# A change to a kernel

A Trainium2 kernel in raw Bass for eight cores. Each change is traced through the code before it is run; then its result is given, and at the end why.

## The inputs

From the reference program:

~~~python
kernel_name = 'mk_sandwich_d1_jaxref_2048_b9476f'
def setup_inputs(seed: int = 0):
    np.random.seed(seed)
    _w = jnp.asarray
    def _L0_attn_setup():
        import jax, jax.numpy as jnp
        import numpy as np
        EMBED_DIM = 2048
        NUM_Q_HEADS = 16
        NUM_KV_HEADS = 4
        HEAD_DIM = EMBED_DIM // NUM_Q_HEADS
        MAX_POS = 4096
        BASE_THETA = 10000.0
        def _precompute_rope(head_dim, base_theta, context_length):
            k = np.arange(0, head_dim, 2)[:head_dim // 2].astype(np.float32)
            inv_freq = 1.0 / base_theta ** (k / head_dim)
            positions = np.arange(context_length, dtype=np.float32)
            angles = positions[:, None] * inv_freq[None, :]
            angles = np.concatenate([angles, angles], axis=-1)
            return (jnp.asarray(np.cos(angles)), jnp.asarray(np.sin(angles)))
        def _apply_rope(x, cos, sin):
            S = x.shape[2]
            H = x.shape[3]
            x1 = x[..., :H // 2]
            x2 = x[..., H // 2:]
            c = cos[:S][None, None, :, :]
            s = sin[:S][None, None, :, :]
            rotated = jnp.concatenate([-x2, x1], axis=-1)
            return (x * c + rotated * s).astype(x.dtype)
        key = jax.random.key(seed)
        kx, kq, kk, kv, ko = jax.random.split(key, 5)
        B, S, D = (2, 2048, EMBED_DIM)
        kv_dim = HEAD_DIM * NUM_KV_HEADS
        std = 0.02
        return {'x': jax.random.normal(kx, (B, S, D), dtype=jnp.float32), 'Wq': jax.random.normal(kq, (D, D), dtype=jnp.float32) * std, 'Wk': jax.random.normal(kk, (kv_dim, D), dtype=jnp.float32) * std, 'Wv': jax.random.normal(kv, (kv_dim, D), dtype=jnp.float32) * std, 'Wo': jax.random.normal(ko, (D, D), dtype=jnp.float32) * std}
    _L0_attn_in = _L0_attn_setup()
    def _L0_ffn_setup():
        import jax, jax.numpy as jnp
        import numpy as np
        EPS = 1e-08
        def _quantize(w):
            gamma = jnp.mean(jnp.abs(w))
            return jnp.clip(jnp.round(w / (gamma + EPS)), -1.0, 1.0)
        def _bitlinear(x, w):
            return jnp.matmul(x, _quantize(w).T)
        key = jax.random.key(seed)
        k1, k2, k3, k4 = jax.random.split(key, 4)
        d, h = (2048, 5632)
        x = jax.random.normal(k1, (4, 2048, d), dtype=jnp.float32)
        w1 = jax.random.normal(k2, (h, d), dtype=jnp.float32)
        w2 = jax.random.normal(k3, (h, d), dtype=jnp.float32)
        w3 = jax.random.normal(k4, (d, h), dtype=jnp.float32)
        return {'x': x, 'w1': w1, 'w2': w2, 'w3': w3}
    _L0_ffn_in = _L0_ffn_setup()
    _d = {
        "L0_attn_x": _L0_attn_in["x"],
        "L0_attn_Wq": _L0_attn_in["Wq"],
        "L0_attn_Wk": _L0_attn_in["Wk"],
        "L0_attn_Wv": _L0_attn_in["Wv"],
        "L0_attn_Wo": _L0_attn_in["Wo"],
        "L0_ffn_w1": _L0_ffn_in["w1"],
        "L0_ffn_w2": _L0_ffn_in["w2"],
        "L0_ffn_w3": _L0_ffn_in["w3"],
    }
    _x0 = _d["L0_attn_x"]
    _d["L0_attn_x"] = jax.random.normal(jax.random.fold_in(jax.random.key(seed), 1), (16, 2048, 2048), dtype=_x0.dtype)
    del _x0
    return _d
~~~

## The kernel

This version passes the check below. Parts that the changes do not touch are left out, as marked.

~~~python
import math
from contextlib import ExitStack
import numpy as np
import ml_dtypes
import concourse.bass as bass
import concourse.mybir as mybir
from concourse.bass_utils import run_bass_kernel_spmd
F32 = mybir.dt.float32
BF16 = mybir.dt.bfloat16
F16 = mybir.dt.float16
F8 = mybir.dt.float8e4
AF = mybir.ActivationFunctionType
ALU = mybir.AluOpType
AX = mybir.AxisListType
N_CORES = 8
P = 128
NB, S, D, HD, NQ, NKV, HF = 2, 2048, 2048, 128, 16, 4, 5632
KV = NKV * HD
GRP = NQ // NKV
TT = S // P
DC = D // P
NT = NB * TT
NST = 4
HP = HF // P // 2
HH = HF // 2
NU3 = 4 * HP
SCALE = 1.0 / math.sqrt(HD)
CSHIFT = 30.0
EPS = 1e-5
QEPS = 1e-8
KB = 1024
STEPS = [(h, qg) for h in range(NQ) for qg in range(4)]
NSTEP = len(STEPS)
PAIRS = []
FIRST = []
for _s, (_h, _qg) in enumerate(STEPS):
    FIRST.append(len(PAIRS))
    PAIRS += [(_s, "off", 2 * _j) for _j in range(2 * _qg)]
    PAIRS += [(_s, "da", 4 * _qg), (_s, "db", 4 * _qg + 2)]
NPAIR = len(PAIRS)
FIRST.append(NPAIR)
PAIR_COLS = {"off": 1024, "da": 896, "db": 384}
ATT_RING = 6
PRODS = [(1, 0), (6, 1), (7, 2), (5, 3), (2, 0), (4, 2), (3, 3)]
LHS = {1: 4, 2: 5, 3: 3, 4: 6, 5: 2, 6: 0, 7: 1}
RHS = {1: 4, 2: 5, 3: 6, 4: 3, 5: 0, 6: 1, 7: 2}
NU = 2 * HP
NGU = 2 * NU
NG = NGU // 2
G_AT = [[i for i in range(NG) if i * 60 // NG == st] for st in range(NSTEP)]
G_UP_TO = [sum(len(x) for x in G_AT[:st + 1]) for st in range(NSTEP)]
THR_AT = {31: 0, 61: 1}
EARLY_AT = {(62, 2): (TT, 0), (62, 4): (TT, 1), (63, 1): (TT + 1, 0), (63, 4): (TT + 1, 1)}
P_LATE = 12
Q_FIRST = [(mat, p, half) for p in range(P_LATE) for mat in range(2) for half in range(2)]
Q_LATE = [(mat, p, half) for p in range(P_LATE, HP) for mat in range(2) for half in range(2)]
QD_UNITS = Q_FIRST[1::3]
QA_UNITS = [u for i, u in enumerate(Q_FIRST) if i % 3 != 1]
assert len(QD_UNITS) == NQ and len(QA_UNITS) == 2 * NQ
SIGNS_AFTER = [(0, 1), (1, 2), (1, 3), (1, 4)]
Q_INNER = [{}, {2: 2, 3: 5}, {3: 3, 4: 3, 5: 3}, {3: 2, 4: 2, 5: 2, 6: 2, 7: 2}]
class Sem:
    def __init__(self, nc, stack, name, step=1):
        self.h = stack.enter_context(nc.semaphore(name))
        self.step = step
    def up(self):
        return self.h, self.step
    def ge(self, k):
        assert k > 0
        return self.h, k * self.step
class Mem:
    def __init__(self, nc, stack, ins, out):
        self.ins, self.out = ins, out
        self.ps = stack.enter_context(nc.psum_tensor("PS", [P, 4096], F32))
        self.lo = 20480
        self.hi = nc.SBUF_PARTITION_SIZE_BYTES - 32
        self.arena = nc.alloc_sbuf_tensor_at("ARENA", [P, self.hi - self.lo], mybir.dt.uint8, offset=self.lo)
        def dt(name, shape, dtype):
            return nc.dram_tensor(name, shape, dtype, kind="Internal").ap()
        self.wo_h = dt("wo_h", [DC, P, D], BF16)
        self.oT_h = dt("oT_h", [NB, NQ, P, S], BF16)
        self.y_h = dt("y_h", [NT * P, D], F32)
        self.xT_h = dt("xT_h", [NST, 2, 2, P, 8, 512], F16)
        self.wv_h = dt("wv_h", [2, HP, 2, P, 7 * 512], F8)
        self.w3v_h = dt("w3v_h", [2, 7, P, HP, 512], F8)
        self.hv_h = dt("hv_h", [NST, 7, 4, P, HP, P], F16)
        self.f_h = dt("f_h", [NT * P, 1024], F32)
        self.thr_h = dt("thr_h", [4, 1], F32)
        o = 0
        self.ident = self.sb(o, [P, P], BF16)
        self.ident16 = self.sb(o + 256, [P, P], F16)
        self.mask = self.sb(o + 512, [P, P], BF16)
        o = 768
        self.c_eps = self.sb(o, [P, 1], F32)
        self.c_eps16 = self.sb(o + 4, [P, 1], F32)
        self.c_ncs = self.sb(o + 8, [P, 1], F32)
        self.c_zero = self.sb(o + 12, [P, 1], F32)
        self.thr = self.sb(o + 16, [P, 4], F32)
        self.nthr = self.sb(o + 32, [P, 4], F32)
        self.gs = self.sb(o + 48, [P, 4], F32)
        self.gsum = self.sb(o + 64, [1, 8], F32)
        self.rec = [self.sb(o + 96 + 16 * i, [P, 4], F32) for i in range(2)]
        self.bn = [self.sb(o + 128 + 96 * i, [P, 4, 6], F32) for i in range(4)]
        self.mv = [self.sb(o + 512 + 8 * i, [P, 2], F32) for i in range(4)]
        self.lnv = [self.sb(o + 544 + 4 * i, [P, 1], F32) for i in range(4)]
        self.rstd = [self.sb(o + 560 + 4 * i, [P, 1], F32) for i in range(4)]
        self.nmr = [self.sb(o + 576 + 4 * i, [P, 1], F32) for i in range(2)]
        o = 1536
        self.gpart = self.sb(o, [P, NGU], F32)
        self.gpart3 = self.sb(o + 4 * NGU, [P, NU3], F32)
        o = 2304
        self.cos = self.sb(o, [P, S], F16)
        self.ssin = self.sb(o + 4 * KB, [P, S], F16)
        a0 = o + 8 * KB
        self.ln1T = self.sb(a0, [P, DC, S], F16)
        o = a0 + 64 * KB
        self.kT = self.sb(o, [P, NKV, S], BF16)
        self.vaug = self.sb(o + 16 * KB, [P, NKV, TT, HD + 1], BF16)
        o += 16 * KB + 16512
        self.qT = [self.sb(o + 4 * KB * i, [P, S], BF16) for i in range(2)]
        self.wq = [self.sb(o + 8 * KB + 4 * KB * i, [P, DC, P], BF16) for i in range(2)]
        self.att = [self.sb(o + 16 * KB + 2 * KB * i, [P, 1024], BF16) for i in range(ATT_RING)]
        self.onrm = [self.sb(o + 28 * KB + KB * i, [P, 4, P], BF16) for i in range(2)]
        self.oTs = [self.sb(o + 30 * KB + KB * i, [P, 512], BF16) for i in range(2)]
        self.rtmp = self.sb(o + 32 * KB, [P, 512], BF16)
        o += 33 * KB
        bg = o
        self.wk = self.sb(bg, [P, NKV, DC, HD], BF16)
        self.wv = self.sb(bg + 16 * KB, [P, DC, KV], BF16)
        self.sga = [self.sb(bg + 8 * KB * i, [P, 2048], F16) for i in range(2)]
        self.sgc = [self.sb(bg + 4 * KB + 8 * KB * i, [P, 2048], F16) for i in range(2)]
        self.var = [self.sb(bg + 16 * KB + 8 * KB * i, [P, 8, 512], F16) for i in range(2)]
        o += 32 * KB
        xo = o
        self.xa = [self.sb(xo + i, [P, D], F32) for i in (0, 8 * KB, 24 * KB)]
        self.rawd = [self.sb(xo + 16 * KB, [P, 2048], F32), self.xa[2]]
        self.ln1 = [self.sb(xo + 16 * KB + 4 * KB * i, [P, D], F16) for i in range(2)]
        self.wo = self.sb(a0, [P, DC, D], BF16)
        o = a0 + 64 * KB
        self.oTl = [self.sb(o + 8 * KB * i, [P, NQ, 256], BF16) for i in range(2)]
        self.yp = self.sb(o + 16 * KB, [P, D], F32)
        self.ys = [self.sb(o + 24 * KB + 8 * KB * i, [P, D], F32) for i in range(2)]
        self.xst = [self.sb(x, [P, DC, 256], F16) for x in (o + 48 * KB + 256, o + 40 * KB)]
        self.oTl0 = self.sb(o + 24 * KB + 16512, [P, NQ, 256], BF16)
        o3 = a0 + 120 * KB + 512
        o4 = a0 + 160 * KB + 512
        assert o4 <= xo
        at0 = [o3, o3 + 8 * KB, o3 + 16 * KB, a0, o3 + 24 * KB, o3 + 32 * KB, a0 + 8 * KB]
        at1 = [a0 + 80 * KB + 8 * KB * i for i in range(5)] + [o4, o4 + 8 * KB]
        self.xv = [[self.sb(x, [P, 8, 512], F16) for x in at] for at in (at0, at1)]
        self.wr = [self.sb(x, [P, 2, 7, 4, P], F8) for x in (xo + 24 * KB, a0 + 64 * KB, a0 + 72 * KB)]
        self.varu = self.sb(a0 + 16 * KB, [P, 8, 512], F16)
        o = a0 + 24 * KB
        self.p1 = self.sb(o, [P, 512], F32)
        self.p7 = self.sb(o + 2 * KB, [P, 512], F32)
        self.u = self.sb(o + 4 * KB, [P, 512], F32)
        self.w = self.sb(o + 6 * KB, [P, 512], F32)
        self.hst = self.sb(o + 8 * KB, [P, 8, 4, 2, P], F16)
        self.c1 = self.sb(o + 24 * KB, [P, 3, 512], F32)
        self.c2 = self.sb(o + 30 * KB, [P, 3, 512], F32)
        self.sig = self.sb(o + 36 * KB, [P, 512], F32)
        self.ru = [self.sb(o4 + 8 * KB * i, [P, 2048], F32) for i in range(2)]
        o = o4 + 16 * KB
        self.raw3 = [self.sb(o + 4 * KB * i, [P, 1024], F32) for i in range(2)]
        o = 2304
        self.sgu = [self.sb(o + 4 * KB * i, [P, 2048], F16) for i in range(2)]
        self.sg3a = self.sb(o, [P, 1024], F16)
        self.sg3c = self.sb(o + 2 * KB, [P, 1024], F16)
        self.var3 = self.sb(o + 4 * KB, [P, 8, 256], F16)
        d0 = 2304
        wat = {4: d0, 1: d0 + 11 * KB, 2: o3, 0: o3 + 11 * KB, 5: o3 + 22 * KB,
               3: d0 + 24 * KB, 6: d0 + 35 * KB}
        self.w3 = [self.sb(wat[i], [P, HP, 512], F8) for i in range(7)]
        hs = 5632
        hat = [o3 + 33 * KB, o4 + 16 * KB, xo + 24 * KB]
        o = d0 + 46 * KB
        hat += [o + hs * i for i in range(8)]
        o += hs * 8
        self.hr = [self.sb(x, [P, HP, P], F16) for x in hat]
        self.fb = [self.sb(o + 8 * KB * i, [P, 2, 1024], F32) for i in range(2)]
        self.gb = [self.sb(o + 16 * KB + 4 * KB * i, [P, 1024], F32) for i in range(2)]
# ... lines 182 to 200 left out
    def f(self, bank, width=512):
        return self.ps[:, bank * 512:bank * 512 + width]
    def h(self, bank, dtype, width):
        return self.ps[:].bitcast(dtype)[:, bank * 1024:bank * 1024 + width]
class Sems:
    def __init__(self, nc, stack):
        def one(name, step=1):
            return Sem(nc, stack, name, step)
# ... lines 209 to 290 left out
def kv_index(b, tq, g):
    return (b * 4 + tq) * 4 + g
def rope_done_k(b, tq, g):
    return 4 * (b * 80 + tq * 4 + g + 1)
def rope_done_q(b, h, qg):
    return 4 * (b * 80 + 16 + h * 4 + qg + 1)
def q_index(b, h, qg):
    return b * 64 + h * 4 + qg
NQU = NST * HP
NHR = 11
def kv_order(b, tq):
    if b == 0 and tq == 0:
        return [("K", g) for g in range(NKV)] + [("V", g) for g in range(NKV)]
    return [(k, g) for g in range(NKV) for k in ("K", "V")]
UV_SLOT = {4: 0, 2: 1, 6: 2, 5: 3, 0: 4, 1: 5, 3: 6}
def late_job(q, slot):
    if 1 <= q <= 4:
        return 3 * (q - 1) + slot
    i = 12 + 2 * (q - 5) + slot // 2
    return i if slot != 1 and q >= 5 and i < len(Q_LATE) else None
def gamma_job(q, slot):
    i = 3 * (q - 19) + slot
    return i if 0 <= i < NU3 else None
def quant_job(q, slot):
    i = 3 * (q - 52) + slot
    return i if 0 <= i < NU3 else None
THR3_AT = 49
W3_AT = NQU - 6
def d_token(i):
    return (i // 4) * 1024 + (i % 4) * P
def sync_program(e, m, s):
    ins = m.ins
    def x_tile(t):
        if t >= 3:
            e.wait_ge(*s.l1n.ge(t - 2))
        b, i = divmod(t, TT)
        if t == TT:
            e.wait_ge(*s.ga.ge(NG))
            e.wait_ge(*s.gd.ge(NG))
        e.dma_start(m.xa[t % 3][:], ins["x"][b, i * P:(i + 1) * P, :]).then_inc(*s.ld_xa[t % 3].up())
# ... lines 331 to 336 left out
    for b in range(NB):
        for st, (h, qg) in enumerate(STEPS):
            n = b * NSTEP + st
            if b == 0 and st == NSTEP - 4:
                for t in range(TT, TT + 3):
                    x_tile(t)
            e.wait_ge(*s.oc.ge(n + 1))
            e.dma_start(m.oT_h[b, h, :, qg * 512:(qg + 1) * 512], m.oTs[n % 2][:]).then_inc(*s.st_o[n % 2].up())
            if b == 0 and st >= NSTEP - 3:
                x_tile(TT + 3 + st - (NSTEP - 3))
            if b == 1 and st == NSTEP - 5:
                e.wait_ge(*s.qp.ge(2 * 64))
                e.wait_ge(*s.st_o[0].ge(NSTEP // 2))
                e.wait_ge(*s.st_o[1].ge(NSTEP // 2))
                e.dma_start(m.oTl0[:], m.oT_h[0, :, :, 0:256].rearrange("h p t -> p h t")).then_inc(*s.ld_o0.up())
                e.wait_ge(*s.wo_c.ge(DC))
# ... lines 353 to 359 left out
    def o_load(k):
        b, i = divmod(k, 8)
        if k >= 3:
            e.wait_ge(*s.wop.ge(4 * 2 * (k - 1)))
        e.dma_start(m.oTl[k % 2][:], m.oT_h[b, :, :, i * 256:(i + 1) * 256].rearrange("h p t -> p h t")
                    ).then_inc(*s.ld_o[k % 2].up())
    def xr_load(g):
        b, i = divmod(g, TT)
        if g >= 2:
            e.wait_ge(*s.yv.ge(4 * (g - 1)))
        e.dma_start(m.xa[g % 2][:], ins["x"][b, i * P:(i + 1) * P, :]).then_inc(*s.ld_xr[g % 2].up())
    def y_keep(g):
        e.wait_ge(*s.ya.ge(g + 1))
        e.dma_start(m.y_h[g * P:(g + 1) * P, :], m.ys[g % 2][:]).then_inc(*s.st_y[g % 2].up())
    def x_store(g):
        st, th, c0 = g // 8, g % 8 // 4, (g - 1) % 4 * P
        k = g // 2
        e.wait_ge(*s.ev3.ge(2 * (g + 1)))
        for kh in range(2):
            e.dma_start(m.xT_h[st, kh, th, :, :, c0:c0 + 256], m.xst[k % 2][:, 8 * kh:8 * kh + 8, :]
                        ).then_inc(*s.st_x[k % 2].up())
    e.wait_ge(*s.sqa.ge(2 * NQ))
    xr_load(0)
    xr_load(1)
    e.wait_ge(*s.av.ge(2 * NPAIR))
    o_load(1)
    o_load(2)
    e.wait_ge(*s.st_o[0].ge(NSTEP))
    e.wait_ge(*s.st_o[1].ge(NSTEP))
    for g in range(NT):
        if g % 2 == 0 and g >= 4 and g // 2 + 1 < NT // 2:
# ... lines 391 to 411 left out
        st, p = divmod(q, HP)
# ... lines 413 to 458 left out
def xv_load(e, m, s, st, k):
    for i in range(2):
        e.wait_ge(*s.st_x[i].ge(4 * (st + 1)))
    if st >= 2:
        e.wait_ge(*s.up.ge(14 * HP * (st - 1)))
    xv = m.xv[st % 2]
    at, kh, th = ((4, 0, 0), (2, 0, 1), (6, 1, 1))[k]
    e.dma_start(xv[UV_SLOT[at]][:], m.xT_h[st, kh, th]).then_inc(*s.ld_xv[st % 2].up())
def x21_load(e, m, s, st):
    e.dma_start(m.xv[st % 2][UV_SLOT[5]][:], m.xT_h[st, 1, 0]).then_inc(*s.ld_x21[st % 2].up())
def w_load(e, m, s, k):
    q, mat = divmod(k, 2)
    if k >= 3:
        e.wait_ge(*s.up.ge(7 * (k - 2)))
    if P_LATE <= q < HP:
        e.wait_ge(*s.st_vu.ge(4 * (q - P_LATE) + 2 * mat + 2))
    for half in range(2):
        e.dma_start(m.wr[k % 3][:, half].rearrange("p a b c -> p (a b c)"), m.wv_h[mat, q % HP, half]
                    ).then_inc(*s.ld_w[k % 3].up())
def h_store(e, m, s, q):
    st, p = divmod(q, HP)
    e.wait_ge(*s.uv.ge(16 * (q + 1)))
    for a in range(7):
        e.dma_start(m.hv_h[st, a, :, :, p - 1:p + 1, :].rearrange("i p k t -> p i (k t)"),
                    m.hst[:, a].rearrange("p i k t -> p i (k t)")).then_inc(*s.st_h.up())
def h_load(e, m, s, k):
    r, k7 = divmod(k, 7)
    i = r % 16
    if k >= NHR:
        e.wait_ge(*s.dn.ge(k - NHR + 1))
    e.dma_start(m.hr[k % NHR][:], m.hv_h[i // 4, LHS[PRODS[k7][0]], i % 4]).then_inc(*s.ld_h[k % NHR].up())
def f_store(e, m, s, r):
    t0 = d_token(r)
    e.wait_ge(*s.da.ge(3 * r + 3))
    e.wait_ge(*s.dv.ge(5 * r + 5))
    e.dma_start(m.f_h[t0:t0 + P, :], m.fb[r % 2][:, 0, :]).then_inc(*s.st_f[r % 2].up())
    e.dma_start(m.f_h[t0 + 512:t0 + 512 + P, :], m.fb[r % 2][:, 1, :]).then_inc(*s.st_f[r % 2].up())
def y_store(e, m, s, r):
    t0 = d_token(r - 16)
    for half in range(2):
        b, t = divmod(t0 + 512 * half, S)
        e.wait_ge(*s.fo.ge(2 * (r - 16) + half + 1))
        e.dma_start(m.out[b, t:t + P, :], m.yl[half][:].rearrange("p a b -> p (a b)")
                    ).then_inc(*s.st_out[half].up())
def gpsimd_program(e, m, s):
    ins = m.ins
    def wq_load(i):
        if i >= 2:
            e.wait_ge(*s.qp.ge(4 * (i - 1)))
        e.dma_start(m.wq[i % 2].rearrange("p a b -> p (a b)"), ins["wq"][i % NQ]).then_inc(*s.ld_wq[i % 2].up())
    def unit(u):
        mat, r = divmod(u, NU)
        return (mat,) + divmod(r, 2)
    def a_load(i):
        mat, p, half = unit(2 * i) if i < NG else QA_UNITS[i - NG]
        if 2 <= i < NG + 2:
            e.wait_ge(*s.ga.ge(i - 1))
        elif i >= NG + 2:
            e.wait_ge(*s.sqa.ge(i - 1 - NG))
        e.dma_start(m.xa[i % 2][:], ins["w12"][mat, p, half]).then_inc(*s.ld_ra[i % 2].up())
    def d_load(i):
        mat, p, half = unit(2 * i + 1) if i < NG else QD_UNITS[i - NG]
        if 2 <= i < NG + 2:
            e.wait_ge(*s.gd.ge(i - 1))
        elif i >= NG + 2:
            e.wait_ge(*s.vqd.ge(7 * (i - 2 - NG) + 2))
        e.dma_start(m.rawd[i % 2][:], ins["w12"][mat, p, half]).then_inc(*s.ld_rd[i % 2].up())
    def v_store(var, u, landed):
        mat, p, half = u
        e.dma_start(m.wv_h[mat, p, half], var[:, 0:7, :].rearrange("p a b -> p (a b)")).then_inc(*landed.up())
# ... lines 529 to 551 left out
    for st, (h, qg) in enumerate(STEPS):
        if qg == 0:
            wq_load(h + 2)
        while n < G_UP_TO[min(st + 1, NSTEP - 1)]:
            a_load(n)
            d_load(n)
# ... lines 558 to 560 left out
        if st in THR_AT:
# ... lines 562 to 581 left out
    def ru_load(i):
        mat, p, half = Q_LATE[i]
        if i >= 2:
            e.wait_ge(*s.squ.ge(i - 1))
        e.dma_start(m.ru[i % 2][:], ins["w12"][mat, p, half]).then_inc(*s.ld_ru[i % 2].up())
    def r3_load(i):
        if i >= 2:
            if i - 2 < NU3:
                e.wait_ge(*s.g3a.ge(i - 1))
            else:
                e.wait_ge(*s.s3.ge(i - 1 - NU3))
        e.dma_start(m.raw3[i % 2][:], ins["w3"][i % NU3]).then_inc(*s.ld_r3[i % 2].up())
    def v3_store(i):
        j, k, sub = i // (2 * HP), i // 2 % HP, i % 2
        e.wait_ge(*s.q3.ge(4 * (i + 1)))
        e.dma_start(m.w3v_h[j, :, :, k, sub * 256:(sub + 1) * 256].rearrange("a p c -> p a c"),
                    m.var3[:, 0:7, :]).then_inc(*s.st_v3.up())
# ... lines 599 to 616 left out
    def f_and_y(r):
        for half in range(2):
            tok = d_token(r - 16) + 512 * half
            e.dma_start(m.gb[half][:], m.f_h[tok:tok + P, :]).then_inc(*s.ld_g[half].up())
        for half in range(2):
            tok = d_token(r - 16) + 512 * half
            if r > 16:
                e.wait_ge(*s.st_out[half].ge(r - 16))
            e.dma_start(m.yl[half][:].rearrange("p a b -> p (a b)"), m.y_h[tok:tok + P, :]
                        ).then_inc(*s.ld_y[half].up())
# ... lines 627 to 637 left out
def tensor_program(e, m, s):
    def transposes(ln, bank, half, done):
        for k in range(8):
            dc = 8 * half + k
            mm = e.transpose(m.h(bank, F16, 1024)[:, k * P:(k + 1) * P], ln[:, dc * P:(dc + 1) * P], m.ident16[:])
        mm.then_inc(*done.up())
    def transposes1(t):
        e.wait_ge(*s.l1n.ge(t + 1))
        if t == TT + 2:
            e.wait_ge(*s.oc.ge(NSTEP))
        if t >= 1:
            e.wait_ge(*s.ev1.ge(2 * t))
        for half in range(2):
            transposes(m.ln1[t % 2], 6 + half, half, s.tp1)
    def transposes_early(t, half):
        if half == 0:
            e.wait_ge(*s.l1n.ge(t + 1))
        if t == TT and half == 0:
            e.wait_ge(*s.rope.ge(rope_done_q(0, NQ - 1, 3)))
        else:
            e.wait_ge(*s.ev1.ge(2 * t + half))
        transposes(m.ln1[t % 2], 6, half, s.tp1)
    def transposes3(g):
        e.wait_ge(*s.l3v.ge(3 * (g + 1)))
        if g >= 1:
            e.wait_ge(*s.ev3.ge(2 * g))
        else:
            e.wait_ge(*s.oc.ge(2 * NSTEP))
        for half in range(2):
            transposes(m.ln1[g % 2], 6 + half, half, s.tp3)
    def kv(b):
        t0 = b * TT
        if b == 0:
            e.wait_ge(*s.ld_c.ge(3))
        else:
            e.wait_ge(*s.ex.ge(NPAIR))
        for t in range(t0 + 2 * b, t0 + 4):
            transposes1(t)
        before = []
        for tq in range(4):
            e.wait_ge(*s.ev1.ge(2 * (t0 + 4 * tq + 4)))
            for kind, g in kv_order(b, tq):
                j = len(before)
                if j >= 4:
                    k0, q0, g0 = before[j - 4]
                    if k0 == "K":
                        e.wait_ge(*s.rope.ge(rope_done_k(b, q0, g0)))
                    else:
                        e.wait_ge(*s.vcp.ge(16 * b + 4 * q0 + g0 + 1))
                if tq == 0:
                    if kind == "K":
                        e.wait_ge(*s.ld_wk[g].ge(1))
                    else:
                        e.wait_ge(*s.ld_wv.ge(1))
                if kind == "K":
                    for dc in range(DC):
                        mm = e.matmul(m.f(j % 4), m.wk[:, g, dc, :], m.ln1T[:, dc, tq * 512:(tq + 1) * 512],
                                      start=dc == 0, stop=dc == DC - 1)
                    mm.then_inc(*s.kp.up())
                else:
                    t = 4 * tq + g
                    for dc in range(DC):
                        mm = e.matmul(m.f(j % 4), m.ln1T[:, dc, t * P:(t + 1) * P], m.wv[:, dc, :],
                                      start=dc == 0, stop=dc == DC - 1)
                    mm.then_inc(*s.vp.up())
                    if tq < 3:
                        transposes1(t0 + t + 4)
                before.append((kind, tq, g))
    def q_proj(b, h, qg, d0, d1):
        i = b * NQ + h
        bank = 7 if h == 0 and qg % 2 else 6
        if d0 == 0:
            if qg == 0:
                e.wait_ge(*s.ld_wq[i % 2].ge(i // 2 + 1))
            if h == 0:
                if qg < 2:
                    e.wait_ge(*s.ev1.ge(2 * TT * (b + 1)))
                else:
                    e.wait_ge(*s.rope.ge(rope_done_q(b, 0, qg - 2)))
            elif h == 1 and qg == 0:
                e.wait_ge(*s.rope.ge(rope_done_q(b, 0, 2)))
            elif qg:
                e.wait_ge(*s.rope.ge(rope_done_q(b, h, qg - 1)))
            else:
                e.wait_ge(*s.rope.ge(rope_done_q(b, h - 1, 3)))
        for dc in range(d0, d1):
            mm = e.matmul(m.f(bank), m.wq[i % 2][:, dc, :], m.ln1T[:, dc, qg * 512:(qg + 1) * 512],
                          start=dc == 0, stop=dc == DC - 1)
        if d1 == DC:
            mm.then_inc(*s.qp.up())
    def scores(b, n):
        st, kind, kt = PAIRS[n]
        h, qg = STEPS[st]
        if n == 0:
            e.wait_ge(*s.rope.ge(rope_done_k(b, 3, 3)))
            e.wait_ge(*s.vcp.ge(TT * (b + 1)))
        if n == FIRST[st]:
            e.wait_ge(*s.rope.ge(rope_done_q(b, h, qg)))
        if n >= 2:
            e.wait_ge(*s.ex.ge(b * NPAIR + n - 1))
        kT = m.kT[:, h // GRP]
        q = m.qT[h % 2][:, qg * 512:(qg + 1) * 512]
        bank = 2 * (n % 2)
        if kind == "off":
            e.matmul(m.f(bank), kT[:, kt * P:(kt + 1) * P], q, start=True, stop=True)
            mm = e.matmul(m.f(bank + 1), kT[:, kt * P + P:kt * P + 2 * P], q, start=True, stop=True)
        elif kind == "da":
            e.matmul(m.f(bank), kT[:, kt * P:(kt + 1) * P], q, start=True, stop=False, skip_group_check=True)
            e.matmul(m.f(bank + 1, 384), kT[:, kt * P + P:kt * P + 2 * P], q[:, P:512], start=True, stop=False,
                     skip_group_check=True)
            e.matmul(m.f(bank, P), m.ident[:], m.mask[:], start=False, stop=True, skip_group_check=True)
            mm = e.matmul(m.f(bank + 1, P), m.ident[:], m.mask[:], start=False, stop=True, skip_group_check=True)
        else:
            ps = m.f(bank)
            e.matmul(ps[:, 0:256], kT[:, kt * P:(kt + 1) * P], q[:, 256:512], start=True, stop=False,
                     skip_group_check=True)
            e.matmul(ps[:, 256:384], kT[:, kt * P + P:kt * P + 2 * P], q[:, 384:512], start=False, stop=False,
                     skip_group_check=True)
            e.matmul(ps[:, 0:P], m.ident[:], m.mask[:], start=False, stop=False, skip_group_check=True)
            mm = e.matmul(ps[:, 256:384], m.ident[:], m.mask[:], start=False, stop=True, skip_group_check=True)
        mm.then_inc(*s.sc.up())
    def avs(b, n):
        st, kind, kt = PAIRS[n]
        h, qg = STEPS[st]
        e.wait_ge(*s.ex.ge(b * NPAIR + n + 1))
        if n == FIRST[st] and b * NSTEP + st:
            e.wait_ge(*s.nv.ge(2 * (b * NSTEP + st)))
        att = m.att[(b * NPAIR + n) % ATT_RING]
        at = 0
        for k in range(2):
            q0 = {"off": 0, "da": k, "db": 2 + k}[kind]
            for qt in range(q0, 4):
                bank, c = 4 + qt // 2, qt % 2 * (HD + 1)
                mm = e.matmul(m.f(bank)[:, c:c + HD + 1], att[:, at:at + P], m.vaug[:, h // GRP, kt + k, :],
                              start=kt + k == 0 and qt % 2 == 0, stop=kt + k == 4 * qg + qt, skip_group_check=True)
                at += P
        mm.then_inc(*s.av.up())
    def o_transposes(b, st):
        n = b * NSTEP + st
        e.wait_ge(*s.nv.ge(2 * (n + 1)))
        if st == 0:
            e.wait_ge(*s.rope.ge(rope_done_q(b, 0, 3)))
        if n:
            e.wait_ge(*s.oc.ge(n))
        for qt in range(4):
            mm = e.transpose(m.h(7, BF16, 512)[:, qt * P:(qt + 1) * P], m.onrm[n % 2][:, qt, :], m.ident[:])
        mm.then_inc(*s.ot.up())
    def attention(b):
        for qg in range(4):
            q_proj(b, 0, qg, 0, DC)
        scores(b, 0)
        scores(b, 1)
        for n in range(NPAIR + 1):
            if n >= 1:
                avs(b, n - 1)
            if n + 2 < NPAIR:
                scores(b, n + 2)
            if n == NPAIR:
                break
            st = PAIRS[n][0]
            h, qg = STEPS[st]
            k = n - FIRST[st]
            if k == 0 and st:
                h0, qg0 = STEPS[st - 1]
                if h0 + 1 < NQ:
                    q_proj(b, h0 + 1, qg0, sum(Q_INNER[qg0].values()), DC)
            if k in Q_INNER[qg] and h + 1 < NQ:
                d0 = sum(v for i, v in Q_INNER[qg].items() if i < k)
                q_proj(b, h + 1, qg, d0, d0 + Q_INNER[qg][k])
            if st and k == 1:
                o_transposes(b, st - 1)
            if b == 0 and (st, k) in EARLY_AT:
                transposes_early(*EARLY_AT[st, k])
        o_transposes(b, NSTEP - 1)
    def out_proj():
        e.wait_ge(*s.ex.ge(2 * NPAIR))
        e.wait_ge(*s.nv.ge(2 * 2 * NSTEP))
        for g in range(NT):
            k = g // 2
            o = m.oTl[k % 2] if k else m.oTl0
            if k == 0:
                e.wait_ge(*s.ld_o0.ge(1))
            elif g % 2 == 0:
                e.wait_ge(*s.ld_o[k % 2].ge((k + 1) // 2))
            for seg in range(4):
                n = 4 * g + seg
                if g == 0:
                    e.wait_ge(*s.ld_wo[seg].ge(1))
                if n >= 6:
                    e.wait_ge(*s.yv.ge(n - 5))
                for h in range(NQ):
                    mm = e.matmul(m.f(n % 6), o[:, h, g % 2 * P:g % 2 * P + P],
                                  m.wo[:, h, seg * 512:(seg + 1) * 512], start=h == 0, stop=h == NQ - 1)
                mm.then_inc(*s.wop.up())
            if g >= 1:
                transposes3(g - 1)
    def up_proj():
        for q in range(NQU):
            st, p = divmod(q, HP)
            xv = m.xv[st % 2]
            for mat in range(2):
                k = 2 * q + mat
                e.wait_ge(*s.ld_w[k % 3].ge(2 * (k // 3 + 1)))
                wr = m.wr[k % 3]
                for prod, bank in PRODS:
                    up_waits(q, mat, prod)
                    for kk in range(8):
                        mm = e.matmul(m.f(4 * mat + bank), wr[:, kk // 4, LHS[prod], kk % 4, :],
                                      xv[UV_SLOT[RHS[prod]]][:, kk, :], start=prod in (1, 6, 7, 5) and kk == 0,
                                      stop=kk == 7, skip_group_check=True)
                    mm.then_inc(*s.up.up())
                if q == 0 and mat == 0:
                    transposes3(NT - 1)
    def up_waits(q, mat, prod):
        st, p = divmod(q, HP)
        if p == 0 and mat == 0:
            if prod == 1:
                e.wait_ge(*s.ld_xv[st % 2].ge(3 * (st // 2 + 1)))
            if prod == 6:
                e.wait_ge(*s.xt.ge(4 * st + 3))
            if prod == 2:
                e.wait_ge(*s.ld_x21[st % 2].ge(st // 2 + 1))
            if prod == 4:
                e.wait_ge(*s.xt.ge(4 * st + 4))
        if q == 0:
            if prod == 1:
                e.wait_ge(*s.yv.ge(4 * NT))
            if mat == 1 and prod == 7:
                e.wait_ge(*s.ev3.ge(2 * NT))
        elif prod == 1:
            if mat == 0:
                e.wait_ge(*s.ua.ge(6 * (q - 1) + 3))
            else:
                e.wait_ge(*s.uv.ge(16 * (q - 1) + 8))
        elif prod == 6:
            e.wait_ge(*s.uv.ge(16 * (q - 1) + (6 if mat else 1)))
        elif prod == 7:
            e.wait_ge(*s.uv.ge(16 * (q - 1) + (9 if mat else 3)))
        elif prod == 5:
            e.wait_ge(*s.uv.ge(16 * (q - 1) + (11 if mat else 5)))
        if prod == 2:
            e.wait_ge(*s.ua.ge(6 * q + (5 if mat else 1)))
        elif prod == 4:
            e.wait_ge(*s.ua.ge(6 * q + (6 if mat else 2)))
        elif prod == 3:
            e.wait_ge(*s.uv.ge(16 * q + (7 if mat else 2)))
    def down_proj():
        e.wait_ge(*s.uv.ge(16 * (NQU - 1) + 12))
        e.wait_ge(*s.ua.ge(6 * NQU))
        for r in range(32):
            j, i = divmod(r, 16)
            for k7, (prod, bank) in enumerate(PRODS):
                k = 7 * r + k7
                e.wait_ge(*s.ld_h[k % NHR].ge(k // NHR + 1))
                if i == 0:
                    e.wait_ge(*s.ld_w3[RHS[prod]].ge(j + 1))
                if r >= 2 and prod == 1:
                    e.wait_ge(*s.da.ge(3 * (r - 2) + 3))
                if r >= 2 and prod == 6:
                    e.wait_ge(*s.dv.ge(5 * (r - 2) + 1))
                if r >= 2 and prod == 7:
                    e.wait_ge(*s.dv.ge(5 * (r - 2) + 3))
                if r >= 2 and prod == 5:
                    e.wait_ge(*s.dv.ge(5 * (r - 2) + 5))
                if prod == 2:
                    e.wait_ge(*s.da.ge(3 * r + 1))
                if prod == 4:
                    e.wait_ge(*s.da.ge(3 * r + 2))
                if prod == 3:
                    e.wait_ge(*s.dv.ge(5 * r + 2))
                for kk in range(HP):
                    mm = e.matmul(m.f(4 * (r % 2) + bank), m.hr[k % NHR][:, kk, :], m.w3[RHS[prod]][:, kk, :],
                                  start=prod in (1, 6, 7, 5) and kk == 0, stop=kk == HP - 1, skip_group_check=True)
                mm.then_inc(*s.dn.up())
    for b in range(NB):
        kv(b)
        attention(b)
    out_proj()
    up_proj()
    down_proj()
def vector_program(e, m, s):
    def stats1(t):
        e.wait_ge(*s.ld_xa[t % 3].ge(t // 3 + 1))
        for c in range(4):
            bn = e.bn_stats(m.bn[t % 2][:, c, :], m.xa[t % 3][:, c * 512:(c + 1) * 512])
        bn.then_inc(*s.l1s.up())
        e.wait_ge(*s.l1s.ge(2 * t + 1))
        e.bn_aggr(m.mv[t % 2][:], m.bn[t % 2][:]).then_inc(*s.l1s.up())
    def norm1(t):
        e.wait_ge(*s.l1a.ge(2 * (t + 1)))
        if t >= 2:
            e.wait_ge(*s.tp1.ge(2 * (t - 1)))
        e.tensor_scalar(m.ln1[t % 2][:], m.xa[t % 3][:], m.mv[t % 2][:, 0:1], m.rstd[t % 2][:],
                        ALU.subtract, ALU.mult).then_inc(*s.l1n.up())
    def rope(n, src, dst, cols):
        h2 = HD // 2
        e.tensor_mul(dst, src, m.cos[:, cols]).then_inc(*s.rope.up())
        if n:
            e.wait_ge(*s.rope.ge(4 * n))
        e.tensor_mul(m.rtmp[0:h2, :], src[h2:HD], m.ssin[0:h2, cols]).then_inc(*s.rope.up())
        e.tensor_mul(m.rtmp[h2:HD, :], src[0:h2], m.ssin[h2:HD, cols]).then_inc(*s.rope.up())
        e.wait_ge(*s.rope.ge(4 * n + 3))
        e.tensor_add(dst, dst, m.rtmp[:]).then_inc(*s.rope.up())
    def rope_k(b, tq, g):
        j = [(4 * q + x[1], i + 8 * q) for q in range(4) for i, x in enumerate(kv_order(b, q)) if x[0] == "K"]
        bank = dict(j)[4 * tq + g] % 4
        cols = slice(tq * 512, (tq + 1) * 512)
        e.wait_ge(*s.kp.ge(kv_index(b, tq, g) + 1))
        rope(b * 80 + tq * 4 + g, m.f(bank), m.kT[:, g, cols], cols)
    def rope_q(b, h, qg):
        cols = slice(qg * 512, (qg + 1) * 512)
        e.wait_ge(*s.qp.ge(q_index(b, h, qg) + 1))
        rope(b * 80 + 16 + h * 4 + qg, m.f(7 if h == 0 and qg % 2 else 6), m.qT[h % 2][:, cols], cols)
# ... lines 951 to 969 left out
    def normalise(b, st):
        n = b * NSTEP + st
        av = m.ps[:, 4 * 512:6 * 512].rearrange("p (a c) -> p a c", a=2)[:, :, 0:2 * (HD + 1)]
        av = av.rearrange("p a (t d) -> p a t d", t=2)
        rec = m.rec[n % 2].rearrange("p (a t d) -> p a t d", a=2, t=2)
        e.wait_ge(*s.av.ge(b * NPAIR + FIRST[st + 1]))
        e.reciprocal(rec, av[:, :, :, HD:HD + 1]).then_inc(*s.nv.up())
        e.wait_ge(*s.nv.ge(2 * n + 1))
        if n >= 2:
            e.wait_ge(*s.ot.ge(n - 1))
        e.tensor_mul(m.onrm[n % 2].rearrange("p (a t) d -> p a t d", a=2), av[:, :, :, 0:HD],
                     rec.to_broadcast((P, 2, 2, HD))).then_inc(*s.nv.up())
    def unit_abs(i):
        e.wait_ge(*s.ld_rd[i % 2].ge(i // 2 + 1))
        e.reduce_sum(m.gpart[:, 2 * i + 1:2 * i + 2], m.rawd[i % 2][:], axis=AX.X, apply_absolute_value=True
                     ).then_inc(*s.gd.up())
    def unit_sums(v, done, at):
        e.wait_ge(*done.ge(at))
        e.tensor_add(v[:, 2], v[:, 7], v[:, 6]).then_inc(*done.up())
        e.tensor_sub(v[:, 1], v[:, 4], v[:, 7]).then_inc(*done.up())
        e.wait_ge(*done.ge(at + 1))
        e.tensor_sub(v[:, 0], v[:, 2], v[:, 4]).then_inc(*done.up())
        e.wait_ge(*done.ge(at + 3))
        e.tensor_sub(v[:, 3], v[:, 5], v[:, 0]).then_inc(*done.up())
    def unit_from_signs(i):
        v = m.var[1]
        e.wait_ge(*s.sqa.ge(i + 1))
        if i:
            e.wait_ge(*s.st_va.ge(i))
        e.tensor_add(v[:, 4:8].rearrange("p a b -> p (a b)"), m.sga[i % 2][:], m.sgc[i % 2][:]).then_inc(*s.vqa.up())
        unit_sums(v, s.vqa, 5 * i + 1)
# ... lines 1001 to 1018 left out
    def threshold_sum(mat):
        e.wait_ge(*s.ga.ge(NG // 2 * (mat + 1)))
        e.wait_ge(*s.gd.ge(NG // 2 * (mat + 1)))
        e.reduce_sum(m.gs[:, mat:mat + 1], m.gpart[:, mat * NU:(mat + 1) * NU], axis=AX.X).then_inc(*s.gsv.up())
# ... lines 1023 to 1025 left out
        for st, (h, qg) in enumerate(STEPS):
# ... lines 1027 to 1166 left out
    def down_proj():
        for r in range(32):
            j, i = divmod(r, 16)
            B = 4 * (r % 2)
# ... lines 1171 to 1180 left out
            if 2 <= r < 18:
                e.wait_ge(*s.st_f[r % 2].ge(2 * (r // 2)))
            e.tensor_add(fb[:, 1, 0:512], m.f(B + 2), m.du[:]).then_inc(*s.dv.up())
            e.wait_ge(*s.da.ge(3 * r + 2))
            e.wait_ge(*s.dv.ge(5 * r + 2))
            e.tensor_add(fb[:, 1, 512:1024], m.dw[:], m.dp7[:]).then_inc(*s.dv.up())
            e.wait_ge(*s.dn.ge(7 * r + 7))
            e.tensor_add(fb[:, 0, 512:1024], m.f(B + 3), m.du[:]).then_inc(*s.dv.up())
            if j:
                last_norm(r)
    def last_norm(r):
        x = r - 16
        fb = m.fb[r % 2]
        e.wait_ge(*s.da.ge(3 * r + 3))
        e.wait_ge(*s.dv.ge(5 * r + 5))
        for half in range(2):
            e.wait_ge(*s.ld_g[half].ge(x + 1))
            gb = m.gb[half]
            e.bn_stats(m.bn[half][:, 0, :], fb[:, half, 0:512])
            e.bn_stats(m.bn[half][:, 1, :], fb[:, half, 512:1024])
            e.bn_stats(m.bn[half][:, 2, :], gb[:, 0:512])
            e.bn_stats(m.bn[half][:, 3, :], gb[:, 512:1024]).then_inc(*s.l4v.up())
            e.wait_ge(*s.l4v.ge(10 * x + 2 * half + 1))
            e.bn_aggr(m.mv[half][:], m.bn[half][:]).then_inc(*s.l4v.up())
        for half in range(2):
            gb, yl = m.gb[half], m.yl[half]
            mean, rstd = m.mv[half][:, 0:1], m.rstd[half][:]
            e.wait_ge(*s.l4a.ge(2 * (2 * x + half + 1)))
            e.tensor_scalar(fb[:, half, :], fb[:, half, :], mean, rstd, ALU.subtract, ALU.mult
                            ).then_inc(*s.l4v.up())
            e.tensor_scalar(gb[:], gb[:], mean, rstd, ALU.subtract, ALU.mult).then_inc(*s.l4v.up())
            e.wait_ge(*s.ld_y[half].ge(x + 1))
            e.wait_ge(*s.l4v.ge(10 * x + 4 + 3 * half + 1))
            e.tensor_add(yl[:, :, 512:1024], yl[:, :, 512:1024],
                         fb[:, half, :].rearrange("p (a b) -> p a b", a=2)).then_inc(*s.l4v.up())
            e.wait_ge(*s.l4v.ge(10 * x + 4 + 3 * half + 2))
            e.tensor_add(yl[:, :, 0:512], yl[:, :, 0:512],
                         gb[:].rearrange("p (a b) -> p a b", a=2)).then_inc(*s.fo.up())
    e.memset(m.c_eps[:], EPS).then_inc(*s.mset.up())
    e.memset(m.c_eps16[:], 16 * EPS).then_inc(*s.mset.up())
    e.memset(m.c_ncs[:], -CSHIFT).then_inc(*s.mset.up())
    e.memset(m.c_zero[:], 0.0).then_inc(*s.mset.up())
    e.memset(m.vaug[:, :, :, HD:HD + 1], 1.0).then_inc(*s.mset.up())
    for b in range(NB):
        kv(b)
        attention(b)
    out_proj()
    up_proj()
    down_proj()
def scalar_program(e, m, s):
    def ln_exp(k, var, go, up, n, eps):
        e.activation(m.lnv[k][:], var, AF.Ln, bias=eps).then_inc(*up.up())
        e.wait_ge(*up.ge(2 * n + 1))
        e.activation(m.rstd[k][:], m.lnv[k][:], AF.Exp, scale=-0.5).then_inc(*up.up())
    def ln_exp1(t):
        e.wait_ge(*s.l1s.ge(2 * (t + 1)))
        ln_exp(t % 2, m.mv[t % 2][:, 1:2], s.l1s, s.l1a, t, EPS)
    def evict1(t, halves=(0, 1)):
        c0 = t % TT * P
        for half in halves:
            bank = 6 if t in (TT, TT + 1) else 6 + half
            e.wait_ge(*s.tp1.ge(2 * t + half + 1))
            e.copy(m.ln1T[:, 8 * half:8 * half + 8, c0:c0 + P],
                   m.h(bank, F16, 1024).rearrange("p (a b) -> p a b", a=8)).then_inc(*s.ev1.up())
    def v_copy(b, tq, g):
        j = kv_order(b, tq).index(("V", g)) + 8 * tq
        e.wait_ge(*s.vp.ge(b * TT + 4 * tq + g + 1))
        e.copy(m.vaug[:, :, 4 * tq + g, 0:HD], m.f(j % 4).rearrange("p (g d) -> p g d", g=NKV)
               ).then_inc(*s.vcp.up())
    def kv(b):
        t0 = b * TT
        if b == 0:
            ln_exp1(t0)
        for t in range(t0 + 2 * b, t0 + 4):
            ln_exp1(t + 1)
            evict1(t)
        for tq in range(4):
            for g in range(NKV):
                t = 4 * (tq + 1) + g
                if t + 1 < TT:
                    ln_exp1(t0 + t + 1)
                v_copy(b, tq, g)
                if t < TT:
                    evict1(t0 + t)
    def o_copy(b, st):
        n = b * NSTEP + st
        e.wait_ge(*s.ot.ge(n + 1))
        if n >= 2:
            e.wait_ge(*s.st_o[n % 2].ge(n // 2))
        e.copy(m.oTs[n % 2][:], m.h(7, BF16, 512)).then_inc(*s.oc.up())
    def unit_abs(i):
        e.wait_ge(*s.ld_ra[i % 2].ge(i // 2 + 1))
        e.activation(m.xa[i % 2][:], m.xa[i % 2][:], AF.Abs, accum_out=m.gpart[:, 2 * i:2 * i + 1]).then_inc(*s.ga.up())
    def unit_signs(i, part):
        k, mat = NG + i, QA_UNITS[i][0]
        if part == 0:
            if i == 0:
                e.wait_ge(*s.thr_g.ge(6))
            if i >= 2:
                e.wait_ge(*s.vqa.ge(5 * (i - 2) + 1))
            e.wait_ge(*s.ld_ra[k % 2].ge(k // 2 + 1))
        dst, th = (m.sga[i % 2], m.nthr) if part < 2 else (m.sgc[i % 2], m.thr)
        cols = slice(part % 2 * 1024, part % 2 * 1024 + 1024)
        sign = e.activation(dst[:, cols], m.xa[k % 2][:, cols], AF.Sign, bias=th[:, mat:mat + 1])
        if part == 3:
            sign.then_inc(*s.sqa.up())
    def attention(b):
        copied = 0
        for n in range(NPAIR):
            G = b * NPAIR + n
            st, kind, _ = PAIRS[n]
            h, qg = STEPS[st]
            k = n - FIRST[st]
            cols = PAIR_COLS[kind]
            e.wait_ge(*s.sc.ge(G + 1))
            if G >= ATT_RING:
                e.wait_ge(*s.av.ge(G - ATT_RING + 1))
            at = 2 * (n % 2) * 512
            e.activation(m.att[G % ATT_RING][:, 0:cols], m.ps[:, at:at + cols], AF.Exp, scale=SCALE,
                         bias=-CSHIFT).then_inc(*s.ex.up())
            if n == FIRST[copied + 1] + 3:
                o_copy(b, copied)
                copied += 1
            if b == 0:
                if k == 1 and st:
                    for i in G_AT[st - 1]:
                        unit_abs(i)
                if st > NSTEP - 4 and k == 1:
                    ln_exp1(TT + st - (NSTEP - 3))
                if (st, k - 2) in EARLY_AT:
                    evict1(EARLY_AT[st, k - 2][0], (EARLY_AT[st, k - 2][1],))
                elif st == NSTEP - 1 and k == 0:
                    evict1(TT, (1,))
            elif k in SIGNS_AFTER[qg]:
                unit_signs(2 * h + qg // 2, 2 * (qg % 2) + SIGNS_AFTER[qg].index(k))
        while copied < NSTEP:
            o_copy(b, copied)
            copied += 1
    def evict3(g):
        if g % 2 == 0 and g >= 4:
            e.wait_ge(*s.st_x[g // 2 % 2].ge(2 * (g // 4)))
        c0 = g % 2 * P
        for half in range(2):
            e.wait_ge(*s.tp3.ge(2 * g + half + 1))
            e.copy(m.xst[g // 2 % 2][:, 8 * half:8 * half + 8, c0:c0 + P],
                   m.h(6 + half, F16, 1024).rearrange("p (a b) -> p a b", a=8)).then_inc(*s.ev3.up())
    def out_proj():
        for g in range(NT):
            e.wait_ge(*s.l2v.ge(3 * g + 2))
            ln_exp(2, m.mv[2][:, 1:2], s.l2v, s.l2a, g, EPS)
            if g >= 1:
                evict3(g - 1)
            e.wait_ge(*s.l2v.ge(3 * g + 3))
            if g >= 2:
                e.wait_ge(*s.st_y[g % 2].ge(g // 2))
            e.activation(m.ys[g % 2][:], m.yp[:], AF.Identity, bias=m.nmr[g % 2][:]).then_inc(*s.ya.up())
            e.wait_ge(*s.l3v.ge(3 * g + 2))
            ln_exp(3, m.mv[3][:, 1:2], s.l3v, s.l3a, g, EPS)
    def w3_slot(q, slot):
        i = late_job(q, slot)
        if i is not None:
            mat = Q_LATE[i][0]
            e.wait_ge(*s.ld_ru[i % 2].ge(i // 2 + 1))
            if i:
                e.wait_ge(*s.vqu.ge(5 * (i - 1) + 1))
            e.activation(m.sgu[0][:], m.ru[i % 2][:], AF.Sign, bias=m.nthr[:, mat:mat + 1])
            e.activation(m.sgu[1][:], m.ru[i % 2][:], AF.Sign, bias=m.thr[:, mat:mat + 1]).then_inc(*s.squ.up())
        i = gamma_job(q, slot)
        if i is not None:
            e.wait_ge(*s.ld_r3[i % 2].ge(i // 2 + 1))
            e.activation(m.raw3[i % 2][:], m.raw3[i % 2][:], AF.Abs, accum_out=m.gpart3[:, i:i + 1]
                         ).then_inc(*s.g3a.up())
        i = quant_job(q, slot)
        if i is not None:
            k = NU3 + i
            if i == 0:
                e.wait_ge(*s.thr_g.ge(9))
            else:
                e.wait_ge(*s.g3v.ge(i))
            e.wait_ge(*s.ld_r3[k % 2].ge(k // 2 + 1))
            e.activation(m.sg3a[:], m.raw3[k % 2][:], AF.Sign, bias=m.nthr[:, 2:3])
            e.activation(m.sg3c[:], m.raw3[k % 2][:], AF.Sign, bias=m.thr[:, 2:3]).then_inc(*s.s3.up())
    def up_proj():
        for q in range(NQU):
            e.wait_ge(*s.up.ge(14 * q + 1))
            if q:
                e.wait_ge(*s.uv.ge(16 * (q - 1) + 6))
            e.copy(m.p1[:], m.f(0)).then_inc(*s.ua.up())
            e.wait_ge(*s.up.ge(14 * q + 3))
            if q:
                e.wait_ge(*s.uv.ge(16 * (q - 1) + 10))
            e.copy(m.p7[:], m.f(2)).then_inc(*s.ua.up())
            w3_slot(q, 0)
            e.wait_ge(*s.up.ge(14 * q + 5))
            e.activation(m.sig[:], m.f(0), AF.Sigmoid, scale=0.5).then_inc(*s.ua.up())
            if q == 0:
                evict3(NT - 1)
            e.wait_ge(*s.uv.ge(16 * q + 5))
            c1 = m.c1[:].rearrange("p a b -> p (a b)")
            e.activation(c1, c1, AF.Sigmoid, scale=0.5).then_inc(*s.ua.up())
            e.wait_ge(*s.up.ge(14 * q + 8))
            e.copy(m.p1[:], m.f(4)).then_inc(*s.ua.up())
            w3_slot(q, 1)
            e.wait_ge(*s.up.ge(14 * q + 10))
            e.wait_ge(*s.uv.ge(16 * q + 4))
            e.copy(m.p7[:], m.f(6)).then_inc(*s.ua.up())
            w3_slot(q, 2)
    def down_proj():
        for r in range(32):
            B = 4 * (r % 2)
            e.wait_ge(*s.dn.ge(7 * r + 1))
            if r:
                e.wait_ge(*s.dv.ge(5 * (r - 1) + 1))
            e.copy(m.dp1[:], m.f(B)).then_inc(*s.da.up())
            if r >= 17:
                last_exp(r - 17)
            e.wait_ge(*s.dn.ge(7 * r + 3))
            if r:
                e.wait_ge(*s.dv.ge(5 * (r - 1) + 4))
            e.copy(m.dp7[:], m.f(B + 2)).then_inc(*s.da.up())
            e.wait_ge(*s.dn.ge(7 * r + 5))
            if 2 <= r < 18:
                e.wait_ge(*s.st_f[r % 2].ge(2 * (r // 2)))
            elif r >= 18:
                e.wait_ge(*s.fo.ge(2 * (r - 18) + 2))
            e.copy(m.fb[r % 2][:, 0, 0:512], m.f(B)).then_inc(*s.da.up())
        last_exp(15)
    def last_exp(x):
        for half in range(2):
            e.wait_ge(*s.l4v.ge(10 * x + 2 * half + 2))
            ln_exp(half, m.mv[half][:, 1:2], s.l4v, s.l4a, 2 * x + half, 16 * EPS)
    e.wait_ge(*s.mset.ge(5))
    for b in range(NB):
        kv(b)
        attention(b)
    out_proj()
    up_proj()
    down_proj()
def host_constants():
    k = np.arange(0, HD, 2)[:HD // 2].astype(np.float32)
    inv_freq = 1.0 / 10000.0 ** (k / HD)
    angles = np.arange(4096, dtype=np.float32)[:, None] * inv_freq[None, :]
    angles = np.concatenate([angles, angles], axis=-1)
    cos = np.cos(angles)[:S].astype(np.float32)
    sin = np.sin(angles)[:S].astype(np.float32)
    ssin = np.concatenate([-sin[:, :HD // 2], sin[:, HD // 2:]], axis=1)
    pp, cc = np.meshgrid(np.arange(P), np.arange(P), indexing="ij")
    mask = np.where(pp > cc, np.float32(-1e30), np.float32(0.0))
# ... lines 1429 to 1431 left out
def build_nc():
    nc = bass.Bass("TRN2", target_bir_lowering=False)
    def inp(name, shape, dtype=F32):
        return nc.dram_tensor(name, shape, dtype, kind="ExternalInput").ap()
# ... lines 1436 to 1441 left out
    out = nc.dram_tensor("out", [NB, S, D], F32, kind="ExternalOutput").ap()
# ... lines 1443 to 1451 left out
            def _(e):
                sync_program(e, m, s)
            @block.gpsimd
            def _(e):
                gpsimd_program(e, m, s)
            @block.tensor
            def _(e):
                tensor_program(e, m, s)
            @block.vector
            def _(e):
                vector_program(e, m, s)
            @block.scalar
            def _(e):
                scalar_program(e, m, s)
    return nc
def host_layout(wq, wk, wv, wo, w1, w2, w3):
    def heads(w, n):
        return np.ascontiguousarray(w.reshape(n, HD, DC, P).transpose(0, 3, 2, 1)).reshape(n, P, DC * HD)
    def up_blocks(w):
        v = w.reshape(2, HP, P, 2, 2, 4, P).transpose(1, 4, 6, 0, 3, 5, 2).reshape(HP, 2, P, 4, 4 * P)
        return v[:, :, :, [0, 1, 3, 2], :].reshape(HP, 2, P, 4 * 512)
    def down_blocks(w):
        v = w.reshape(2, 2, 2, 256, 2, HP, P).transpose(1, 5, 2, 6, 4, 0, 3).reshape(NU3, P, 4, 256)
        return np.ascontiguousarray(v[:, :, [0, 2, 3, 1], :]).reshape(NU3, P, 4 * 256)
# ... lines 1476 to 1482 left out
    def f32(a):
        return np.ascontiguousarray(np.asarray(a, np.float32))
# ... lines 1485 to 1492 left out
~~~

## The check

Each version is built for the chip and then run in the instruction-level simulator with its race detector on. The run must end, and the outputs must be finite and agree with the reference within bounds. A version can fail by a data race, a semaphore race, a deadlock, NaN or inf, wrong values, a read of memory that it has not written, or a refusal by the build. The simulator fills memory that was never written with NaN and refuses most reads of bytes that still belong to an earlier tile. The race detector takes semaphore waits and drains, with what follows from them, as order. Queue order serves between TensorE's matmuls and transposes, except in the row-tile case below; on another engine it does not order a compute instruction's write after an earlier compute instruction's read, whatever the distance. It also counts as data races, when nothing orders them, two engines on one PSUM bank and 32-partition quadrant, reads included; two matmuls from different row tiles of one tiling mode into one bank and quadrant; and two Pool instructions in which different Q7 cores both read or both write the same 16 partitions, the cores being counted from each operand's start partition. A wait on an engine's compute instruction covers its earlier compute instructions. Most reads of SBUF or PSUM bytes last written under another tensor's name are refused, padding included.

## Change 1, to the kernel above

~~~diff
--- before.py
+++ after.py
@@ -58,7 +58,7 @@
 QA_UNITS = [u for i, u in enumerate(Q_FIRST) if i % 3 != 1]
 assert len(QD_UNITS) == NQ and len(QA_UNITS) == 2 * NQ
 SIGNS_AFTER = [(0, 1), (1, 2), (1, 3), (1, 4)]
-Q_INNER = [{}, {2: 2, 3: 5}, {3: 3, 4: 3, 5: 3}, {3: 2, 4: 2, 5: 2, 6: 2, 7: 2}]
+Q_INNER = [{}, {3: 7}, {4: 5, 5: 4}, {4: 2, 5: 2, 6: 3, 7: 3}]
 class Sem:
     def __init__(self, nc, stack, name, step=1):
         self.h = stack.enter_context(nc.semaphore(name))
@@ -787,25 +787,27 @@
             q_proj(b, 0, qg, 0, DC)
         scores(b, 0)
         scores(b, 1)
-        for n in range(NPAIR + 1):
-            if n >= 1:
-                avs(b, n - 1)
+        turned = 0
+        for n in range(NPAIR + 2):
+            if n >= 2:
+                avs(b, n - 2)
             if n + 2 < NPAIR:
                 scores(b, n + 2)
-            if n == NPAIR:
-                break
+            if n == FIRST[turned + 1] + 2 and turned < NSTEP - 1:
+                o_transposes(b, turned)
+                turned += 1
+            if n >= NPAIR:
+                continue
             st = PAIRS[n][0]
             h, qg = STEPS[st]
             k = n - FIRST[st]
-            if k == 0 and st:
+            if k == 1 and st:
                 h0, qg0 = STEPS[st - 1]
                 if h0 + 1 < NQ:
                     q_proj(b, h0 + 1, qg0, sum(Q_INNER[qg0].values()), DC)
             if k in Q_INNER[qg] and h + 1 < NQ:
                 d0 = sum(v for i, v in Q_INNER[qg].items() if i < k)
                 q_proj(b, h + 1, qg, d0, d0 + Q_INNER[qg][k])
-            if st and k == 1:
-                o_transposes(b, st - 1)
             if b == 0 and (st, k) in EARLY_AT:
                 transposes_early(*EARLY_AT[st, k])
         o_transposes(b, NSTEP - 1)
@@ -1298,14 +1300,14 @@
             at = 2 * (n % 2) * 512
             e.activation(m.att[G % ATT_RING][:, 0:cols], m.ps[:, at:at + cols], AF.Exp, scale=SCALE,
                          bias=-CSHIFT).then_inc(*s.ex.up())
-            if n == FIRST[copied + 1] + 3:
+            if n == FIRST[copied + 1] + 4:
                 o_copy(b, copied)
                 copied += 1
             if b == 0:
                 if k == 1 and st:
                     for i in G_AT[st - 1]:
                         unit_abs(i)
-                if st > NSTEP - 4 and k == 1:
+                if st > NSTEP - 4 and k == 3:
                     ln_exp1(TT + st - (NSTEP - 3))
                 if (st, k - 2) in EARLY_AT:
                     evict1(EARLY_AT[st, k - 2][0], (EARLY_AT[st, k - 2][1],))
~~~

### Trace

**Step 1, the diff in order.**
- `Q_INNER`: new split of the next head's Q projection over the pair indices k of a step. It touches bank 6, `wq`, `qp`.
- Tensor `attention`: `avs` trails by two pairs instead of one, over `NPAIR + 2` trips. A `turned` counter places `o_transposes` at `FIRST[turned+1] + 2`. The Q tail moves from k=0 to k=1. Touches banks 4 to 7, `av`, `ot`, `qp`.
- Scalar `attention`: `o_copy` moves from +3 to +4, and `ln_exp1` for tiles 16 to 18 from k=1 to k=3.

**Step 2, the projection split.** Steps have 2, 4, 6 and 8 pairs for qg 0 to 3, so a head has 20 pairs and `NPAIR` = 320. The inner keys are 3 for qg 1 (k 0..3), 4,5 for qg 2 (0..5) and 4..7 for qg 3 (0..7). All exist. The sums are 0, 7, 9 and 10. The tail `q_proj(b, h0 + 1, qg0, sum(...), DC)` runs 0..16, 7..16, 9..16 and 10..16. The chunks cover 16 `dc` exactly, in order. k=1 exists even in a two-pair step, and the current step's chunks begin at k≥3, after the older tail. Two groups never mix in bank 6. Every group's first chunk has d0 = 0, so the rope wait guarding bank 6 is met on each group.

**Step 3, are all AV pairs done once?** n=2 gives `avs(0)`; n=320 and 321 give 318 and 319. `scores` runs 0, 1, then 2..319. At n≥320 the `continue` skips `STEPS` use. Complete.

**Step 4, the transposes' places.** `turned`=0: FIRST[1]+2 = 4. `turned`=3: FIRST[4]=20, so n=22, which is FIRST[5]; `turned`=4 then goes at 24. Gaps are at least 2, so none is missed. `turned`=62: FIRST[63]=312, so 314. The last, 63, follows the loop.
`o_transposes(st)` waits `nv` for `normalise(st)`, which waits `av` through FIRST[st+1]-1. That pair is issued at trip FIRST[st+1]+1, one trip earlier. `avs(FIRST[st+1])` at trip +2 also waits this `nv`, and nothing the normalisation needs lies behind it.

**Step 5, can o_copy and the transposes lock?** Transpose `st` waits `oc.ge(n)`, the copy of st-1, made after exp FIRST[st]+4. In a two-pair step the transpose is at trip FIRST[st]+4; scores FIRST[st]+4 were issued at trip FIRST[st]+2. The exp can therefore run. Copy `st` waits for the transpose at trip FIRST[st+1]+2, whose trip comes after scores FIRST[st+1]+4. No cycle. The last loop copy is 62 at 316 < 320, and the `while` takes 63.
`onrm[n % 2]` is rewritten after `ot.ge(n - 1)`, still the transpose two steps back. Bank 7 is protected by `oc`.

**Step 6, the attention ring with AV one pair later.** Exp G waits `av.ge(G - 5)`, so `avs(G-6)` has read the slot. Scores G are issued at trip G-2, where `avs(G-4)` already stands. Six slots suffice. Score banks keep `ex.ge(n - 1)`, and banks 4 and 5 keep the `nv` wait before a new step's start matmul.

**Step 7, qT and ropes.** First scores of (h+1, 0) are at (h, 3) k=6; their Q projection ended at (h, 1) k=1. First scores of (h+1, 1) are at (h+1, 0) k=0; that projection ended at (h, 2) k=1. First scores of (h+1, 3) are issued at (h+1, 2) k=4, and the projection ended at (h+1, 0) k=1. The vector loop body is left out. Whether rope or `normalise` of a step comes first there, both inputs (`avs` of the last pair, then `qp`) are issued by trip FIRST+1, and the first waiter is at FIRST+2 or later.

**Step 8, the early tiles.** Steps 61, 62, 63 have 4, 6, 8 pairs, so k=3 exists. Tile 16's `ln_exp1` follows exp (61, 3), before the transpose at (62, 2). Tile 17's follows (62, 3), before (63, 1). Tile 18's follows (63, 3), with scores (63, 3) issued at (63, 1).
Does (63, 1) lock? `transposes_early(17, 0)` waits `ev1.ge(34)`, from evict (16, 1) after exp (63, 0), whose scores were issued at (62, 4). At (63, 4) the wait is `ev1.ge(35)`, from the evict after exp (63, 3); `ln_exp1(18)` stands before it and waits on vector statistics. Should those sit after `normalise(62)`, its `avs` is at (63, 1), earlier. Then evict (17, 1) at (63, 6) has scores from (63, 4). Scalar order is now `ln_exp1(18)`, evict, then copy 62 at (63, 4); the transpose for that copy is at trip (63, 2). It clears. Bank 6 is free of projections from step 60's tail on, covered by `rope_done_q(b=0, 15, 3)`.

**Step 9, sync queue.** `x_tile(19..21)` waits `l1n` 17, 18, 19. The store for 61 precedes tile 19's wait, so copy 63's `st_o` need is met. No new edge.

**Step 10, gpsimd and the signs of batch 1.** `wq_load(i)` waits `qp.ge(4 * (i - 1))`. The projection (h, 3) now ends at (h, 0) k=1, after `scores(FIRST+3)`, which needs exp FIRST+1. Scalar, after exp FIRST, runs `unit_signs` part 0, which waits `ld_ra`. If the raw load for unit 2h stood behind that weight load in the gpsimd queue, tensor, gpsimd and scalar would wait in a ring. Those gpsimd lines are left out for batch 1. In batch 0 the printed loop loads `G_UP_TO[min(st + 1, ...)]`, a step ahead, and the consumer uses `G_AT[st - 1]` at k=1, so the tail's move leaves room. `a_load` permits two units ahead (`sqa.ge(i - 1 - NG)`), so unit 2h may be loaded once unit 2h-2 is signed at (h-1, 1) k=2. The ring stays possible but is not shown.
The `vqa` wait at (h, 0) k=0 needs vector progress. If that lies behind `normalise(h-1, 3)`, its `avs` opens trip FIRST+1, reached once exp FIRST is done, and scalar stops only after that exp. Closed.

**Step 11, memory in batch change.** `kv(1)` follows all `avs` in the tensor queue and waits `ex.ge(NPAIR)`; `v_copy` waits `vp`, a later matmul than the last AV read. Tiles from 18 on wait `oc.ge(NSTEP)` before bank 7.

**Step 12, weighing.** No access lost its wait: the change moves instructions between existing semaphores, and each producer still precedes its first waiter. The riskiest move is the Q tail to k=1, behind `scores(FIRST+3)`; the transposes at FIRST+2 are closed by `avs` at FIRST+1 and `nv.ge(2 * (n + 1))`. The only residual doubt is a deadlock through the unseen batch 1 gpsimd order. The forecast is a pass.

Verdict before the run: it passes the check (chance of passing: 80 in 100).

### Result

The version passed the check. It also gave the right result on a Trainium2 chip.

## Why change 1 passed

A near version deadlocked:

~~~text
DeadlockException: Deadlock detected!
simulate(): machine quiescent with 5 timeline(s) still parked — deadlock:
  Core 0: SP waits for ACT, ACT waits for DVE, DVE waits for SP.
  Core 0: SP is stuck at I-197 (EventSemaphore, just before kernel.py:344): oc (Sem193) is 59 and must be >= 60. ACT I-45903 (TensorCopy, kernel.py:1272) would add 1, but comes 9 instructions after I-45894, where ACT is stuck; 68 more instructions would add to it.
[cut]
~~~

From that version to this one:

~~~diff
--- before.py
+++ after.py
@@ -1308,5 +1308,5 @@
                     for i in G_AT[st - 1]:
                         unit_abs(i)
-                if st > NSTEP - 4 and k == 1:
+                if st > NSTEP - 4 and k == 3:
                     ln_exp1(TT + st - (NSTEP - 3))
                 if (st, k - 2) in EARLY_AT:
~~~

It holds because the copy of step 59 is issued before scalar asks for tile 16's statistics.

The sync queue starts tiles 16 to 18 in its turn for step 60 (`if b == 0 and st == NSTEP - 4:`). That turn comes after step 59's `e.wait_ge(*s.oc.ge(n + 1))`, which needs `oc` at 60. `stats1(16)` waits on `ld_xa`, and `ln_exp1(16)` waits on `l1s`. So copy 59 has to precede `ln_exp1(16)` on scalar.

The change puts copy 59 at FIRST[60] + 4. Step 60 has two pairs, so that is step 61, k = 2. With `k == 3`, `ln_exp1(16)` follows it. In the earlier kernel, `+ 3` gave k = 1, and `o_copy` stood above `ln_exp1` in the same trip.

The near version keeps `k == 1`. Its message shows SP at `oc` 59, needing 60, and the adding copy 9 instructions after ACT's stop. The code gives the same 9: Ln, wait, Exp, two waits, the pair's Exp, two waits, copy. The part of the message shown names no semaphore for ACT or DVE; the count of 9 puts ACT's stop at the `l1s` wait of `ln_exp1(16)`, and `stats1(16)`, which raises `l1s`, waits for SP's load on `ld_xa`. The rule, from the code, is that an in-order queue cannot reach an instruction behind a wait which depends on it.

The trace in hindsight. The forecast was right, but no step closed the deciding risk. Step 8 placed tile 16 only against the transpose: "Tile 16's `ln_exp1` follows exp (61, 3), before the transpose at (62, 2)". It did not ask whether copy 59, at (61, 2), comes first. Step 9 looked at tiles 19 to 21, ending "No new edge", and passed over tiles 16 to 18, whose loads stand behind `oc` 60. Step 5 tested copies against transposes only.

Step 7 named the left-out vector loop body, and step 10 the left-out gpsimd lines; the passing run shows that neither deadlocks in this version.

To carry over. When a copy is issued later on one queue, follow its semaphore through the store queue to any loads behind that wait, and check that the engine making the copy does not need those loads first.
